# A change to a kernel

A Trainium2 kernel in Tile. Each change is traced through the code before it is run; then its result is given, and at the end why.

## The inputs

The reference program's inputs, by name, type and shape:

~~~text
L0_attn_x: float32 [8, 512, 128]
L0_attn_W_q: float32 [128, 128]
L0_attn_b_q: float32 [128]
L0_attn_W_k: float32 [128, 128]
L0_attn_b_k: float32 [128]
L0_attn_W_v: float32 [128, 128]
L0_attn_b_v: float32 [128]
L0_attn_W_o: float32 [128, 128]
L0_attn_b_o: float32 [128]
L0_attn_rel_k_table: float32 [5, 8]
L0_attn_rel_v_table: float32 [5, 8]
L0_ffn_Wqkv: float32 [6, 128, 3072]
L0_ffn_q_scale: float32 [6, 64]
L0_ffn_k_scale: float32 [6, 64]
L0_ffn_Wo: float32 [6, 1024, 128]
L0_ffn_ln_g: float32 [6, 128]
L0_ffn_ln_b: float32 [6, 128]
L0_ffn_W1: float32 [6, 128, 682]
L0_ffn_b1: float32 [6, 682]
L0_ffn_W2: float32 [6, 341, 128]
L0_ffn_b2: float32 [6, 128]
~~~

## The kernel

This version passes the check below.

~~~python
import math
from contextlib import ExitStack
import numpy as np
import concourse.bass as bass
import concourse.tile as tile
from concourse import mybir
from concourse._compat import with_exitstack
from concourse.masks import make_identity
F32 = mybir.dt.float32
F32R = mybir.dt.float32r
BF16 = mybir.dt.bfloat16
I32 = mybir.dt.int32
AF = mybir.ActivationFunctionType
ALU = mybir.AluOpType
AX = mybir.AxisListType
PSUM = bass.MemoryType.PSUM
P = 128
B, S, E = 8, 512, 128
NT = S // P
NEG = -1.0e30
AH, AD = 16, 8
VW = AH * (AD + 1) + 32 - (AD + 1)
INV = 1.0 / math.sqrt(AD)
PSA = (2, 3, 2)
GROUPS = (((0, 1, 2, 3),), ((0, 1), (2, 3)), ((0,), (1,), (2,), (3,)), ((0,), (1,), (2,), (3,)))
RING = 5
LAG = 4
READY = 13
ENG = dict(ou="A", qs="P", ks="P", mask="P", p6=9)
EARLY = ((6 * 44, 8, 9), (8 * 44 + 9, 2, 9))
DEPTH = 6
H, D = 16, 64
INNER = H * D
W = 32
ORDERS = (
    "p0 p1 v0 f s0 w2 + p2 f p3 q0 f f q1 s1 w2 k0 v1 w1 a0 r a1 w1 k1 v2 v3",
    "p0 s0 w2 p1 p2 v0 q0 f p3 f + f q1 s1 w2 k0 v1 w1 a0 r a1 w1 k1 v2 v3 f",
    "p0 p1 s0 w2 v0 v1 f p2 q0 q1 p3 s1 w2 k0 w1 + a0 r a1 w1 k1 v2 v3",
    "p0 p1 s0 w2 v0 f p2 q0 + q1 p3 v1 s1 w2 k0 w1 a0 r a1 w1 k1 v2 v3",
)
AHEAD = {17 - t: ("table", (t,)) for t in range(NT)}
AHEAD |= {28 - 3 * c: ("projection", (c,)) for c in range(4)}
PSB = (2, 6)
VAR = {'Z': '', 'N': '', 'C': '0', 'D': 0, 'hl': 'P', 'xl': 'P', 'fl': 'P', 'v': 'AAAA', 'q': 'AA', 'k': 'AA', 'pr': 'P', 'R5': 0, 'lo2': 'V'}
NW = P // W
QK_SCALE = 8.0
DFF = int(E * 4 * 2 / 3)
FCH = [(c, min(P, DFF - c)) for c in range(0, DFF, P)]
LN_EPS = 1e-5
LATE = ((slice(0, E // 2), 0), (slice(E // 2, E), 1))
RSQRT = float(0x5F3759DF)
def rsqrt(nc, y, x, t, s=None):
    v = nc.vector
    v.tensor_scalar(y.bitcast(I32), x.bitcast(I32), -0.5, RSQRT, ALU.mult, ALU.add)
    v.tensor_mul(t, x, y)
    v.tensor_mul(t, t, y)
    if s is None:
        v.scalar_tensor_tensor(t, t, -10 / 3, t, ALU.add, ALU.mult)
    else:
        v.tensor_scalar_add(s, t, -10 / 3)
        v.tensor_mul(t, t, s)
    v.scalar_tensor_tensor(y, t, 5.0, y, ALU.add, ALU.mult)
    v.tensor_mul(t, x, y)
    v.scalar_tensor_tensor(t, t, -0.5 * (3 / 8) ** 3, y, ALU.mult, ALU.mult)
    v.scalar_tensor_tensor(y, t, 1.5 * (3 / 8), y, ALU.add, ALU.mult)
@with_exitstack
def kernel_body(ctx: ExitStack, tc: tile.TileContext, i: dict, out: bass.AP):
    nc = tc.nc
    const = ctx.enter_context(tc.tile_pool(name="const", bufs=1))
    state = ctx.enter_context(tc.tile_pool(name="state", bufs=1))
    ident = const.tile([P, P], F32, name="ident")
    make_identity(nc, ident)
    ident_b = const.tile([P, P], BF16, name="ident_b")
    nc.vector.tensor_copy(ident_b, ident)
    xt = state.tile([P, B, S + 1], F32, name="xt")
    nc.vector.memset(xt[:, :, 0:1], 0.0)
    spare = {}
    layers = local_layers(tc, i, ident, ident_b, xt, out, spare)
    rel_attention(tc, i, ident, ident_b, xt, out, layers, spare)
    for _ in layers:
        pass
@with_exitstack
def rel_attention(ctx: ExitStack, tc, i, ident, ident_b, xt, out, layers, spare):
    nc = tc.nc
    next(layers)
    cp = ctx.enter_context(tc.tile_pool(name="a_const", bufs=1))
    p2 = ctx.enter_context(tc.tile_pool(name="a_p2", bufs=2))
    p6 = ctx.enter_context(tc.tile_pool(name="a_p6", bufs=ENG["p6"]))
    p9 = ctx.enter_context(tc.tile_pool(name="a_p9", bufs=9))
    ps_e = ctx.enter_context(tc.tile_pool(name="a_e", bufs=PSA[1], space=PSUM))
    ps_t = ctx.enter_context(tc.tile_pool(name="a_t", bufs=PSA[2], space=PSUM))
    ps_o = ctx.enter_context(tc.tile_pool(name="a_o", bufs=1, space=PSUM))
    spare["pool"] = ps_t
    before = ExitStack()
    bp = before.enter_context(tc.tile_pool(name="a_before", bufs=2, side="right"))
    ps_s = before.enter_context(tc.tile_pool(name="a_s", bufs=PSA[0], space=PSUM, side="right"))
    work = {}
    def rows(x, b):
        return x[b].rearrange("(t p) e -> p t e", p=P)
    def fetch(b):
        x = bp.tile([P, NT, E], F32, name="a_x", bufs=1)
        nc.sync.dma_start(out=x, in_=rows(i["x"], b))
        work[b] = {"x": x, "own": [], "v": [], "kv": [], "q": [], "p": {}}
    def fetch_again(b):
        x = work[b]["x"] = p2.tile([P, NT, E], F32, name="a_res", bufs=1)
        nc.sync.dma_start(out=x, in_=rows(i["x"], b))
        nc.gpsimd.tensor_add(x, x, bias["o"].unsqueeze(1).to_broadcast([P, NT, E]))
    fetch(0)
    weights = cp.tile([P, 4 * E], F32, name="a_weights")
    nc.scalar.dma_start(out=weights, in_=i["a_weights"])
    wqkv, wo = weights[:, : 3 * E], weights[:, 3 * E :]
    given = p2.tile([P, 4 * E + 6 * AD], F32, name="a_biases", tag="a_held", bufs=1)
    nc.sync.dma_start(out=given, in_=i["a_biases"].partition_broadcast(P))
    bias = {n: given[:, k * E : (k + 1) * E] for k, n in enumerate("qkvo")}
    for k, n in enumerate(("k0", "k1", "k2", "v0", "v1", "v2")):
        bias[n] = bp.tile([P, E], F32, name=f"a_bias_{n}", bufs=1)
        nc.gpsimd.tensor_add(
            bias[n].rearrange("p (h d) -> p h d", d=AD),
            bias[n[0]].rearrange("p (h d) -> p h d", d=AD),
            given[:, 4 * E + k * AD : 4 * E + (k + 1) * AD]
            .unsqueeze(1)
            .to_broadcast([P, AH, AD]),
        )
    masks = p2.tile([P, 2 * (P + 1) + 1], F32, name="a_masks", tag="a_res", bufs=1)
    nc.scalar.dma_start(out=masks, in_=i["a_masks"])
    mask_b = bp.tile([P, P + 1], BF16, name="a_mask_b", bufs=1)
    nc.gpsimd.tensor_copy(mask_b, masks[:, : P + 1])
    mask = bp.tile([P, S], F32, name="a_mask", bufs=1)
    nc.gpsimd.memset(mask, 0.0)
    nc.gpsimd.tensor_copy(mask[:, S - P - 1 :], masks[:, : P + 1])
    first = cp.tile([P, 1], F32, name="a_first")
    nc.gpsimd.tensor_copy(first, masks[:, 2 * (P + 1) :])
    kept = [n % RING for n in range(B * NT - 2, B * NT)]
    qz = [
        (cp if n in kept else bp).tile([P, 4, 4, P], F32R, name=f"a_qz{n}", bufs=1)
        for n in range(RING)
    ]
    kTs = [
        (cp if n == (B - 1) % 2 else bp).tile([P, 4, S], F32R, name=f"a_kT{n}", bufs=1)
        for n in range(2)
    ]
    qs, ks = [], []
    for n in range(2):
        t = bp.tile([P, AH, 32], F32, name=f"a_qs{n}", bufs=1)
        nc.gpsimd.memset(t[:, :, 3 * AD :], 0.0)
        qs.append(t)
    for n in range(2):
        t = bp.tile([P, AH, 32], F32, name=f"a_ks{n}", bufs=1)
        nc.gpsimd.memset(t[:, :, 3 * AD :], 0.0)
        nc.gpsimd.memset(t[:, :, 3 * AD : 3 * AD + 2], 1.0)
        ks.append(t)
    vs = [cp.tile([P, NT, VW], F32, name=f"a_v{n}") for n in range(2)]
    for n in "qo":
        kept = cp.tile([P, E], F32, name=f"a_bias_{n}")
        nc.gpsimd.tensor_copy(kept, bias[n])
        bias[n] = kept
    xT = bp.tile([P, S + 1], F32, name="a_xT", bufs=1)
    nc.gpsimd.memset(xT[:, 0:1], 0.0)
    zero = bp.tile([P, 1], F32, name="a_zero", bufs=1)
    nc.gpsimd.memset(zero, 0.0)
    def clear(n):
        for g in range(4):
            rows_of_g = qz[n][:, g].rearrange("p j q -> p (j q)")
            if n:
                nc.scalar.copy(rows_of_g, zero.to_broadcast([P, S]))
            else:
                nc.vector.memset(rows_of_g.bitcast(F32), 0.0)
    def clear_values():
        for v in vs:
            nc.gpsimd.memset(v, 0.0)
            nc.gpsimd.memset(v[:, :, AD : AH * (AD + 1) : AD + 1], 1.0)
    def of_head(v, t):
        return v[:, t, : AH * (AD + 1)].rearrange("p (h d) -> p h d", d=AD + 1)[:, :, 0:AD]
    def heads(t):
        return t.rearrange("p (h d) -> p h d", d=AD)
    def wide(t):
        return t.unsqueeze(2).to_broadcast([P, AH, AD])
    def twice(t):
        return heads(t).unsqueeze(2).to_broadcast([P, AH, 2, AD])
    def turn(src):
        tr = ps_t.tile([P, 4, P], F32, name="a_turn_ps", tag="t")
        for g in range(4):
            nc.tensor.transpose(
                tr[:, g, :], src[:, 4 * g : 4 * g + 4, :].rearrange("p h r -> p (h r)"), ident
            )
        return tr
    latest = {}
    def norm(b):
        x = work[b]["x"]
        bn = bp.tile([P, NT, 6], F32, name="a_bn")
        mv = bp.tile([P, NT, 2], F32, name="a_mv")
        for t in range(NT):
            stats = nc.vector.bn_stats(bn[:, t, :], x[:, t, :])
            if t == 0 and latest:
                tc.add_manual_dep(
                    stats.ins,
                    latest["maxima"].ins.name,
                    mybir.DependencyInfo(mybir.DependencyClass.NoSync, mybir.DependencyReason.DATA),
                    reason="maxima first",
                )
            nc.vector.bn_aggr(mv[:, t, :], bn[:, t, :])
        var = bp.tile([P, NT], F32, name="a_var")
        nc.vector.tensor_scalar_add(var, mv[:, :, 1], LN_EPS)
        rstd = bp.tile([P, NT], F32, name="a_rstd")
        rsqrt(nc, rstd, var, bp.tile([P, NT], F32, name="a_rt"))
        for t in range(NT):
            nc.vector.tensor_scalar(
                x[:, t, :], x[:, t, :], mv[:, t, 0:1], rstd[:, t : t + 1], ALU.subtract, ALU.mult
            )
    def turn_x(b):
        tr = ps_t.tile([P, NT, P], F32, name="a_xn_ps", tag="t")
        for t in range(NT):
            nc.tensor.transpose(tr[:, t, :], work[b]["x"][:, t, :], ident)
        nc.scalar.copy(xT[:, 1 : S + 1], tr.rearrange("p t q -> p (t q)"))
        for r, c in LATE:
            nc.scalar.copy(xt[r, b, c : c + S], tr[r])
    def project(b, t):
        w = work[b]
        ps = ps_t.tile([P, 3, E], F32, name="a_tok_ps", tag="t")
        nc.tensor.matmul(
            ps.rearrange("p a e -> p (a e)"),
            lhsT=xT[:, 1 + t * P : 1 + (t + 1) * P],
            rhs=wqkv,
            start=True,
            stop=True,
        )
        ps1 = ps_t.tile([P, 2, E], F32, name="a_tok1_ps", tag="t")
        nc.tensor.matmul(
            ps1.rearrange("p a e -> p (a e)"),
            lhsT=xT[:, t * P : (t + 1) * P],
            rhs=wqkv[:, E:],
            start=True,
            stop=True,
        )
        q = bp.tile([P, E], F32, name="a_q")
        nc.vector.tensor_add(q, ps[:, 0, :], bias["q"])
        k0 = bp.tile([P, E], F32, name="a_k0", bufs=1)
        nc.vector.tensor_add(k0, ps[:, 1, :], bias["k0"])
        kv = bp.tile([P, 2, E], F32, name="a_kv", bufs=4)
        nc.scalar.copy(kv, ps[:, 1:3, :])
        kv1 = bp.tile([P, 2, E], F32, name="a_kv1", bufs=4)
        nc.scalar.copy(kv1, ps1)
        w["kv"].append((kv, kv1))
        qr, kr = qs[t % 2], ks[t % 2]
        hi = qr[:, :, 0 : 2 * AD].rearrange("p h (a d) -> p h a d", a=2)
        nc.scalar.copy(hi.bitcast(F32R), twice(q))
        (nc.gpsimd if ENG["qs"]=="P" else nc.vector).tensor_sub(qr[:, :, 2 * AD : 3 * AD].bitcast(F32R), heads(q), qr[:, :, 0:AD])
        hi = kr[:, :, 0 : 4 * AD].rearrange("p h (a d) -> p h a d", a=4)[:, :, 0:3:2, :]
        nc.scalar.copy(hi.bitcast(F32R), twice(k0))
        (nc.gpsimd if ENG["ks"]=="P" else nc.vector).tensor_sub(kr[:, :, AD : 2 * AD].bitcast(F32R), heads(k0), kr[:, :, 0:AD])
        w["q"].append(q)
    def own(b, t):
        w = work[b]
        q, (kv, kv1) = w["q"][t], w["kv"][t]
        k1 = bp.tile([P, E], F32, name="a_k1", tag="a_k1", bufs=1)
        k2 = bp.tile([P, E], F32, name="a_k2", bufs=1)
        nc.gpsimd.tensor_add(k1, kv1[:, 0, :], bias["k1"])
        nc.gpsimd.tensor_add(k2, kv[:, 0, :], bias["k2"])
        s = p9.tile([P, 3, AH], F32, name="a_s", bufs=12)
        nc.gpsimd.tensor_mul(k1, k1, q)
        nc.gpsimd.tensor_mul(k2, k2, q)
        nc.vector.tensor_reduce(s[:, 1, :], heads(k1), AX.X, ALU.add)
        nc.vector.tensor_reduce(s[:, 2, :], heads(k2), AX.X, ALU.add)
        if t == 0:
            nc.vector.tensor_scalar_add(s[:, 1, :], s[:, 1, :], first)
        w["own"].append(s)
    def rows_of(b, t):
        return qz[(NT * b + t) % RING]
    def turn_q(b, t):
        q = bp.tile([P, 4, P], F32, name="a_qT", bufs=1)
        nc.scalar.copy(q.bitcast(F32R), turn(qs[t % 2]))
        for j in range(4):
            r = slice(32 * j, 32 * j + 32)
            nc.sync.dma_start(
                out=rows_of(b, t)[r, :, j, :].bitcast(F32), in_=q[r]
            )
    def turn_k(b, t):
        w = work[b]
        if t == 0:
            w["kT"] = kTs[b % 2]
        nc.scalar.copy(w["kT"][:, :, t * P : (t + 1) * P], turn(ks[t % 2]))
    def maxima(b, t, g):
        w = work[b]
        s = w["own"][t]
        n = (t + 1) * P
        m = {1: 4, 2: 2, 3: 1, 4: 1}[t + 1]
        first_key = max(t * P - 1, 0)
        width = n - first_key
        for j in range(0, 4, m):
            sc = ps_s.tile([P, S], F32, name="a_sc_ps")
            sc = sc[:, : m * n].rearrange("p (a k) -> p a k", a=m)
            if m > 1:
                nc.tensor.matmul(
                    sc[:, :, first_key:],
                    lhsT=ident_b,
                    rhs=mask_b[:, P + 1 - width :].unsqueeze(1).to_broadcast([P, m, width]),
                    start=True,
                    stop=False,
                    skip_group_check=True,
                )
            for a in range(m):
                nc.tensor.matmul(
                    sc[:, a, :],
                    lhsT=rows_of(b, t)[:, g, j + a, :],
                    rhs=w["kT"][:, g, :n],
                    start=m == 1,
                    stop=a == m - 1,
                    skip_group_check=True,
                )
            h = 4 * g + j
            if m > 1:
                latest["maxima"] = nc.vector.reduce_max(s[:, 0, h : h + m], sc, axis=AX.X)
            else:
                latest["maxima"] = nc.vector.tensor_tensor_reduce(
                    out=sc[:, 0, :],
                    in0=sc[:, 0, :],
                    in1=mask[:, S - n :],
                    scale=1.0,
                    scalar=-3.0e38,
                    op0=ALU.add,
                    op1=ALU.max,
                    accum_out=s[:, 0, h : h + 1],
                )
            yield
    def take_off(b, t):
        w = work[b]
        s = w["own"][t]
        nm = bp.tile([P, AH], F32, name="a_nm")
        nc.vector.tensor_reduce(
            nm, s.rearrange("p a h -> p h a"), AX.X, ALU.max, negate=True
        )
        parts = w["parts"] = bp.tile([P, 4, 2, 4], F32, name="a_parts")
        hi, lo = (parts[:, :, n, :].rearrange("p j g -> p g j") for n in range(2))
        of = nm.rearrange("p (g j) -> p g j", j=4)
        nc.vector.tensor_copy(hi.bitcast(F32R), of)
        nc.vector.tensor_sub(lo.bitcast(F32R), of, hi)
        s = s[:, 1:3, :]
        nc.gpsimd.tensor_add(s, s, nm.unsqueeze(1).to_broadcast([P, 2, AH]))
        nc.scalar.activation(s, s, AF.Exp, scale=INV)
    def turn_maxima(b, t):
        tr = ps_t.tile([32, P], F32, name="a_nm_ps", tag="t")
        nc.tensor.transpose(tr, work[b]["parts"].rearrange("p j r g -> p (j r g)"), ident)
        nmT = bp.tile([32, P], F32, name="a_nmT")
        nc.scalar.copy(nmT.bitcast(F32R), tr)
        for j in range(4):
            r = 32 * j + 3 * AD
            nc.sync.dma_start(
                out=rows_of(b, t)[r : r + 2, :, j, :].bitcast(F32),
                in_=nmT[8 * j : 8 * j + 8, :],
            )
    def value(b, t):
        w = work[b]
        kv, kv1 = w["kv"][t]
        nc.gpsimd.tensor_add(of_head(vs[b % 2], t), heads(kv[:, 1, :]), heads(bias["v0"]))
        v = p9.tile([P, E], F32, name="a_vo")
        v1 = bp.tile([P, E], F32, name="a_v1", tag="a_k1", bufs=1)
        s = w["own"][t]
        nc.gpsimd.tensor_add(v, kv1[:, 1, :], bias["v1"])
        nc.gpsimd.tensor_add(v1, kv[:, 1, :], bias["v2"])
        nc.gpsimd.tensor_mul(heads(v), heads(v), wide(s[:, 1, :]))
        nc.gpsimd.tensor_mul(heads(v1), heads(v1), wide(s[:, 2, :]))
        nc.gpsimd.tensor_add(v, v, v1)
        nc.gpsimd.tensor_add(s[:, 0, :], s[:, 1, :], s[:, 2, :])
        w["v"].append(v)
    def exponentials(b, t, g, c):
        w = work[b]
        ps = ps_e.tile([P, 4, P], F32, name="a_st_ps")
        nc.tensor.matmul(
            ps.rearrange("p j q -> p (j q)"),
            lhsT=w["kT"][:, g, c * P : (c + 1) * P],
            rhs=rows_of(b, t)[:, g].rearrange("p j q -> p (j q)"),
            start=True,
            stop=True,
        )
        pr = w["p"][t, g, c] = p6.tile([P, 4, P], F32, name="a_p")
        nc.scalar.activation(pr, ps, AF.Exp, scale=INV)
        n = {t: P, t - 1: 1}.get(c, 0)
        if n:
            nc.gpsimd.affine_select(
                out=pr[:, :, :n],
                in_=pr[:, :, :n],
                pattern=[[0, 4], [1, n]],
                compare_op=ALU.is_ge,
                fill=0.0,
                base=(t - c) * P - 2,
                channel_multiplier=-1,
            )
    def product(b, t, groups):
        w = work[b]
        if groups[0] == 0:
            w["o"] = ps_o.tile([P, 4, P], F32, name="a_o_ps")
        o = w["o"]
        for g in groups:
            for c in range(t + 1):
                pr = w["p"].pop((t, g, c))
                for j in range(4):
                    h = (4 * g + j) * (AD + 1)
                    nc.tensor.matmul(
                        o[32 * j : 32 * j + 32, g, :],
                        lhsT=vs[b % 2][:, c, h : h + 32],
                        rhs=pr[:, j, :],
                        start=c == 0,
                        stop=c == t,
                        skip_group_check=True,
                    )
        if groups[-1] == 3:
            w["sum"] = p2.tile([P, 4, P], F32, name="a_ou")
            nc.scalar.copy(w["sum"], o)
    def join(b, t):
        w = work[b]
        s, v = w["own"][t], w["v"][t]
        tr = ps_t.tile([P, 4, P], F32, name="a_ou_ps", tag="t")
        for g in range(4):
            nc.tensor.transpose(tr[:, g, :], w["sum"][:, g, :], ident)
        got = tr.rearrange("p g (h d) -> p (g h) d", d=32)
        rs = p2.tile([P, AH], F32, name="a_rs")
        nc.vector.tensor_add(rs, got[:, :, AD], s[:, 0, :])
        nc.vector.reciprocal(rs, rs)
        nc.vector.tensor_add(heads(v), got[:, :, 0:AD], heads(v))
        nc.gpsimd.tensor_mul(heads(v), heads(v), wide(rs))
    def turn_joined(b):
        w = work[b]
        tr = ps_t.tile([P, NT, P], F32, name="a_oT_ps", tag="t")
        for t in range(NT):
            nc.tensor.transpose(tr[:, t, :], w["v"][t], ident)
        w["oT"] = p2.tile([P, NT, P], F32, name="a_oT", tag="a_held", bufs=1)
        nc.scalar.copy(w["oT"], tr)
    def give(b):
        w = work.pop(b)
        y = ps_t.tile([P, NT, E], F32, name="a_y_ps", tag="t")
        for t in range(NT):
            nc.tensor.matmul(y[:, t, :], lhsT=w["oT"][:, t, :], rhs=wo, start=True, stop=True)
        x = w["x"]
        nc.vector.tensor_add(x, x, y)
        nc.sync.dma_start(out=rows(out, b), in_=x)
    units = 44
    starts = (0, 4, 12, 28, units)
    due, exps = {}, {}
    def at(u, step, *args):
        due.setdefault(u, []).append((step, args))
    e = 0
    for b in range(B):
        u = units * b
        if b:
            at(u - 40, fetch, b)
        at(u - 34, norm, b)
        at(u - 23, turn_x, b)
        for t in range(NT):
            v = u + starts[t]
            at(v - 19, project, b, t)
            at(v - 13, own, b, t)
            at(v - 12, turn_q, b, t)
            at(v - 9, turn_k, b, t)
            v = u + starts[t + 1]
            at(v - 1, take_off, b, t)
            at(v + 6, turn_maxima, b, t)
            at(v + 7, value, b, t)
            e = max(e, v + READY)
            for groups in GROUPS[t]:
                for g in groups:
                    for c in range(t + 1):
                        exps[e] = b, t, g, c
                        e += 1
                at(e - 1 + LAG, product, b, t, groups)
            at(e + 5, join, b, t)
            if t == 2:
                at(e, fetch_again, b)
        at(e + 8, turn_joined, b)
        at(e + 12, give, b)
    at(units * B + 8, before.close)
    for start, step, count in EARLY:
        for n in range(count):
            at(start + step * n, next, layers)
    for n, u in enumerate((-19, -15, -7, 0, 5)):
        at(u, clear, n)
    at(-8, clear_values)
    def maxima_of(b):
        for t in range(NT):
            for g in range(4):
                yield from maxima(b, t, g)
    maxs = iter(())
    with tc.manual_schedule(engines={nc.tensor.engine}):
        for u in range(min(due), max(due) + 1):
            if u in exps:
                exponentials(*exps[u])
            todo = due.get(u, [])
            for step, args in todo:
                if step is product:
                    step(*args)
            b, k = divmod(u, units)
            if k == 0 and 0 <= b < B:
                maxs = maxima_of(b)
            next(maxs, None)
            for step, args in todo:
                if step is not product:
                    step(*args)
def local_layers(tc, i, ident, ident_b, xt, out, spare):
    with ExitStack() as ctx:
        yield from steps_of_layers(ctx, tc, i, ident, ident_b, xt, out, spare)
def steps_of_layers(ctx, tc, i, ident, ident_b, xt, out, spare):
    nc = tc.nc
    def pool(name, bufs, **kw):
        return ctx.enter_context(tc.tile_pool(name=name, bufs=bufs, reuse_waits="tile", **kw))
    wp = pool("b_w", 2, side="right")
    w1p = pool("b_w1", 1, side="right")
    w3p = pool("b_w3", 3, side="right")
    last = {}
    def eng(c):
        return nc.gpsimd if c == "P" else nc.vector
    def ecopy(c):
        return nc.scalar.copy if c == "A" else nc.vector.tensor_copy
    def in_turn(step):
        ins = step.ins
        if "any" in last:
            tc.add_manual_dep(
                ins,
                last["any"].name,
                mybir.DependencyInfo(mybir.DependencyClass.NoSync, mybir.DependencyReason.DATA),
                reason="one table at a time",
            )
        last["any"] = ins
    def split(hi, lo, x, lo_engine=None):
        nc.scalar.copy(hi, x)
        (lo_engine or nc.vector).tensor_sub(lo, x, hi.bitcast(F32))
    def root_tile(n):
        x = spare["pool"].tile([P, 2, n], F32, name="root_ps", tag=spare.get("tag", "t"))
        return x[:, 0], x[:, 1]
    def product(ps, lhs, rhs):
        (ah, al), (bh, bl) = lhs, rhs
        nc.tensor.matmul(ps, lhsT=ah, rhs=bh, start=True, stop=False)
        nc.tensor.matmul(ps, lhsT=ah, rhs=bl, start=False, stop=False)
        nc.tensor.matmul(ps, lhsT=al, rhs=bh, start=False, stop=True)
    def load(l):
        w = {}
        w["1"] = [p2.tile([P, 2 * DFF], F32R, name=f"w1_{k}", bufs=1) for k in ("hi", "lo")]
        for c in range(0, 2 * DFF, DFF):
            raw = wp.tile([P, DFF], F32, name="w1", tag="raw", bufs=2)
            nc.sync.dma_start(out=raw, in_=i["W1"][l, :, c : c + DFF])
            split(*(x[:, c : c + DFF] for x in w["1"]), raw)
        if VAR["D"]:
            raw = wp.tile([P, len(FCH), E], F32, name="w2", tag="raw", bufs=2)
        else:
            raw = w["2f"] = p2.tile([P, len(FCH), E], F32, name="w2", bufs=1)
        if VAR["D"]: w["2"] = [p2.tile([P, len(FCH), E], F32R, name=f"w2_{k}", bufs=1) for k in ("hi", "lo")]
        for n, (c, m) in enumerate(FCH):
            nc.sync.dma_start(out=raw[:m, n, :], in_=i["W2"][l, c : c + m, :])
        for n, (c, m) in enumerate(FCH if VAR["D"] else ()):
            split(*(x[:m, n] for x in w["2"]), raw[:m, n])
        w["g"] = p2.tile([P, 3], F32, name="wg")
        for n, k in enumerate(("ln_g", "ln_b", "b2")):
            nc.sync.dma_start(out=w["g"][:, n : n + 1], in_=i[k][l].unsqueeze(1))
        w["b1"] = p2.tile([P, 2, len(FCH)], F32, name="wb1")
        for a in range(2):
            for n, (c, m) in enumerate(FCH):
                nc.sync.dma_start(
                    out=w["b1"][:m, a, n : n + 1],
                    in_=i["b1"][l, a * DFF + c : a * DFF + c + m].unsqueeze(1),
                )
        return w
    def load_scales(l):
        sc = by_turns[l % 2].tile([P, 4, D], F32, name="wsc")
        nc.sync.dma_start(
            out=sc.rearrange("p a d -> p (a d)"), in_=i["scales"][l].partition_broadcast(P)
        )
        return sc
    def load_table(l, t):
        if t == 0:
            scales[l] = load_scales(l)
        rot = by_turns[l % 2].tile([P, 4, D], F32, name=f"wrot{t}")
        nc.sync.dma_start(out=rot, in_=i["trig"][:, :, t])
        nc.gpsimd.tensor_mul(rot, rot, scales[l])
        tables[l, t] = rot
    def load_projection(l, c):
        raw = wp.tile([P, 512], F32, name="wqk_raw", tag="raw", bufs=2)
        nc.sync.dma_start(out=raw, in_=i["Wqk"][l, c])
        hi = by_turns[l % 2].tile([P, 512], F32R, name=f"wqk_hi{c}")
        lo = by_turns[l % 2].tile([P, 512], F32R, name=f"wqk_lo{c}")
        split(hi, lo, raw)
        projections.setdefault((l, c // 2), []).append((hi, lo))
    def load_values(l):
        joint[l] = []
        for m in range(2):
            wv = wp.tile([P, 2, 2, P], F32, name="wv_raw", tag="raw", bufs=2)
            nc.sync.dma_start(out=wv, in_=i["WvT"][l, m])
            wo = wp.tile([P, 2, 2, E], F32, name="wo_raw", tag="raw", bufs=2)
            nc.sync.dma_start(out=wo, in_=i["Wo"][l, m])
            if l == 0:
                yield
            hi = w3p.tile([P, 2, 4, E], F32R, name="wvo_hi")
            lo = w3p.tile([P, 2, 4, E], F32R, name="wvo_lo")
            joint[l] += [
                [x[:, j].rearrange("p g e -> p (g e)") for x in (hi, lo)] for j in range(2)
            ]
            banks = [
                spare["pool"].tile([P, 2, 2, P], F32, name="wvo_ps", tag=spare.get("tag", "t"))
                for _ in range(2)
            ]
            for j in range(2):
                for g in range(2):
                    for p, ps in enumerate(banks):
                        r = slice(D * p, D * p + D)
                        nc.tensor.matmul(
                            ps[:, j, g, :],
                            lhsT=wv[r, j, g, :],
                            rhs=wo[r, j, g, :],
                            start=True,
                            stop=True,
                        )
            for p, ps in enumerate(banks):
                split(hi[:, :, 2 * p : 2 * p + 2, :], lo[:, :, 2 * p : 2 * p + 2, :], ps)
            yield
            yield
    def shifted(b):
        hi = pq.tile([P, S], F32R, name="xs_hi")
        lo = pq.tile([P, S], F32R, name="xs_lo")
        split(hi, lo, xt[:, b, 0:S], eng(VAR["xl"]))
        return hi, lo
    def halves(xs, t):
        return [x[:, t * P : (t + 1) * P] for x in xs]
    def project(n, c):
        part, a = divmod(c, 2)
        l, b, t = tiles[n]
        if c == 0:
            ready[n] = {"ss": pq.tile([P, 2, H], F32, name="ss")}
        if a == 0:
            ready[n][part] = [
                pq.tile([P, H, 2, D // 2], F32, name="q", bufs=4),
                pq.tile([P, H, 2, D // 2], F32, name="rot", bufs=2),
                pq.tile([P, 2, H, D // 2], F32, name="sq"),
            ]
        q, v, sq = ready[n][part]
        xs, w, ss = streams[l, b], projections[l, part], ready[n]["ss"]
        cos, sin = (
            tables[l, t][:, 2 * part + m, :].rearrange("p (a d) -> p a d", a=2) for m in range(2)
        )
        def wide(x):
            return x.unsqueeze(1).to_broadcast([P, H, D // 2])
        ps = spare["qk"].tile([P, H, D // 2], F32, name="qk_ps", tag=spare.get("tag", "qk"))
        product(ps.rearrange("p h d -> p (h d)"), halves(xs, t), w[a])
        nc.vector.tensor_mul(q[:, :, a], ps, wide(cos[:, a, :]))
        nc.vector.tensor_mul(v[:, :, 1 - a], ps, wide(sin[:, 1 - a, :]))
        nc.scalar.activation(sq[:, a], ps, AF.Square)
        if a == 0:
            return
        adds = nc.vector if n < 2 else nc.gpsimd
        adds.tensor_add(q, q, v)
        if str(part) in VAR["C"]:
            nc.gpsimd.tensor_add(sq[:, 0], sq[:, 0], sq[:, 1])
            nc.vector.tensor_reduce(ss[:, part, :], sq[:, 0], AX.X, ALU.add)
        else:
            nc.vector.tensor_reduce(
                ss[:, part, :], sq.rearrange("p a h d -> p h a d"), AX.XY, ALU.add
            )
        ready[n][part] = q.rearrange("p h a d -> p h (a d)")
    def normalise(n):
        ss = ready[n]["ss"]
        x, t = root_tile(2 * H)
        r = pq.tile([P, 2, H], F32, name="rn")
        nc.vector.tensor_scalar_max(x, ss.rearrange("p m h -> p (m h)"), 1e-24)
        rsqrt(nc, r.rearrange("p m h -> p (m h)"), x, t, pq.tile([P, 2 * H], F32, name="rn_s"))
        for m in range(2):
            q = ready[n][m]
            scales_by = nc.vector if n < 2 else nc.gpsimd
            scales_by.tensor_mul(q, q, r[:, m, :].unsqueeze(2).to_broadcast([P, H, D]))
    def turn_q(n, c):
        if c == 0:
            turned[n] = {"q": p2.tile([P, H // 2, P], F32, name="qT")}
        turn(ready[n][0], c, turned[n]["q"], "q")
    def turn_k(n, c):
        t = tiles[n][2]
        turned[n]["k"] = keys[:, :, t * P : W + (t + 1) * P]
        turn(ready[n][1], c, turned[n]["k"][:, :, W : W + P], "k")
        if c == 1:
            del ready[n]
    def turn(q, c, dst, what):
        tr = ps_x.tile([P, 4, P], F32, name="qkT_ps", tag="x")
        for m in range(4):
            hp = 4 * c + m
            nc.tensor.transpose(
                tr[:, m, :], q[:, 2 * hp : 2 * hp + 2, :].rearrange("p h d -> p (h d)"), ident
            )
        ecopy(VAR[what][c])(dst[:, 4 * c : 4 * c + 4, :], tr)
    def scores(n, g):
        t = tiles[n][2]
        if g == 0:
            probs[n] = {
                "pr": p2.tile([P, 2, 2, NW, 2 * W], F32, name="pr", bufs=1),
                "mx": p2.tile([P, 2, 2, NW], F32, name="mx"),
                "sm": p2.tile([P, 2 * 2 * NW], F32, name="sm"),
            }
        pr, mx, sm = (probs[n][k] for k in ("pr", "mx", "sm"))
        qT, kT = turned[n]["q"], turned[n]["k"]
        mask = masks[:, 0 if t == 0 else 1].rearrange("p w k -> p (w k)")
        banks = [ps_sc.tile([P, NW, 2 * W], F32, name="sc_ps") for _ in range(2)]
        for ps in banks:
            nc.tensor.matmul(
                ps.rearrange("p w k -> p (w k)"),
                lhsT=ident_b,
                rhs=mask,
                start=True,
                stop=False,
                skip_group_check=True,
            )
        for w in range(NW):
            for j in range(4):
                for p, ps in enumerate(banks):
                    r = slice(D * p, D * p + D)
                    nc.tensor.matmul(
                        ps[32 * j : 32 * j + 32, w, :],
                        lhsT=qT[r, 4 * g + j, W * w : W * w + W],
                        rhs=kT[r, 4 * g + j, W * w : W * w + 2 * W],
                        start=False,
                        stop=w == NW - 1,
                        skip_group_check=True,
                    )
        for p, ps in enumerate(banks):
            nc.vector.tensor_reduce(mx[:, p, g], ps, AX.X, ALU.max, negate=True)
            for w in range(NW):
                m = (2 * p + g) * NW + w
                in_turn(
                    nc.scalar.activation(
                        pr[:, p, g, w, :],
                        ps[:, w, :],
                        AF.Exp,
                        bias=mx[:, p, g, w : w + 1],
                        accum_out=sm[:, m : m + 1],
                    ),
                )
        if g == 0:
            return
        del turned[n]
        flat = pr.rearrange("p a g w k -> p (a g w) k")
        nc.vector.reciprocal(sm, sm)
        eng(VAR["pr"]).tensor_mul(flat, flat, sm.unsqueeze(2).to_broadcast([P, 16, 2 * W]))
        pT = p2.tile([P, 2, 2, NW, 2, W], F32, name="pT", bufs=1)
        nc.vector.transpose(
            pT.rearrange("p a g w b q -> p (a g w b q)"), pr.rearrange("p a g w k -> p (a g w k)")
        )
        probs[n] = pT
    def values(n, j):
        l, b, t = tiles[n]
        if j == 0:
            valued[n] = [vp.tile([P, 2, 2, E], F32, name="vw") for _ in range(NW)]
        ps = ps_x.tile([P, 512], F32, name="v_ps", tag="x")
        product(ps, halves(streams[l, b], t), joint[l][j])
        v = p3.tile([P, 512], F32, name="v")
        ecopy(VAR['v'][j])(v, ps)
        for w in range(NW):
            nc.sync.dma_start(
                out=valued[n][w][32 * j : 32 * j + 32].rearrange("p a g e -> p (a g e)"),
                in_=v[W * w : W * w + W, :],
            )
    def attend(n, p):
        t, pT = tiles[n][2], probs[n]
        if p == 0:
            attended[n] = ps_x.tile([P, E], F32, name="y_ps", tag="x")
        y = attended[n]
        keys = [valued[n - 1][-1] if t else None, *valued[n]]
        for g in range(2):
            for half in range(2):
                for w in range(NW):
                    v = keys[w + half]
                    if v is None:
                        continue
                    nc.tensor.matmul(
                        y[W * w : W * w + W, :],
                        lhsT=pT[:, p, g, w, half, :],
                        rhs=v[:, p, g, :],
                        start=(p, g, half) == (0, 0, 0 if keys[w] is not None else 1),
                        stop=(p, g, half) == (1, 1, 1),
                    )
        if p == 0:
            return
        del probs[n]
        ys = p2.tile([P, E], F32, name="ys")
        nc.scalar.copy(ys, y)
        attended[n] = ys
    def add(n):
        l, b, t = tiles[n]
        yT = ps_x.tile([P, P], F32, name="yT_ps", tag="x")
        nc.tensor.transpose(yT, attended.pop(n), ident)
        for r, c in LATE:
            at = xt[r, b, c + t * P : c + (t + 1) * P]
            nc.vector.tensor_add(at, at, yT[r])
    def feed_forward(l, b, w):
        if l == DEPTH - 1:
            res = wp.tile([P, NT, E], F32, name="res", tag="raw", bufs=2)
            nc.sync.dma_start(out=res, in_=token_rows(b))
        xs = p1.tile([P, S], F32, name="fx")
        hi = p1.tile([P, S], F32R, name="fx_hi")
        lo = p1.tile([P, S], F32R, name="fx_lo", tag="fx_lo")
        split(hi, lo, xt[:, b, 0:S], eng(VAR["fl"]))
        yield
        mean = ps_x.tile([P, S], F32, name="mean_ps", tag="x")
        nc.tensor.matmul(mean, lhsT=ones, rhs=hi, start=True, stop=False)
        nc.tensor.matmul(mean, lhsT=ones, rhs=lo, start=False, stop=True)
        nc.vector.scalar_tensor_tensor(xs, mean, -1.0 / E, xt[:, b, 0:S], ALU.mult, ALU.add)
        sq = p1.tile([P, S], F32, name="fsq", tag="fx_lo")
        nc.scalar.activation(sq, xs, AF.Square)
        yield
        var = ps_x.tile([P, NT], F32, name="var_ps", tag="x")
        for t in range(NT):
            nc.tensor.matmul(
                var[:, t : t + 1],
                lhsT=sq[:, t * P : (t + 1) * P],
                rhs=mean_w[:, 0:1],
                start=True,
                stop=True,
            )
        ve, vt = root_tile(NT)
        nc.vector.tensor_scalar_add(ve, var, LN_EPS)
        rstd = p1.tile([P, NT], F32, name="rstd")
        rsqrt(nc, rstd, ve, vt, p1.tile([P, NT], F32, name="rstd_s"))
        parts = [p1.tile([P, NT], F32R, name=f"rstd_{n}") for n in ("hi", "lo")]
        nc.vector.tensor_copy(parts[0], rstd)
        nc.vector.tensor_sub(parts[1], rstd, parts[0].bitcast(F32))
        yield
        dg = [p3.tile([P, NT, P], F32R, name="dg", tag="h", bufs=3) for _ in range(2)]
        for n in range(2):
            nc.gpsimd.tensor_mul(
                dg[n],
                ident.unsqueeze(1).to_broadcast([P, NT, P]),
                parts[n].bitcast(F32).unsqueeze(2).to_broadcast([P, NT, P]),
            )
        wide = ps_x.tile([P, S], F32, name="rstd_ps", tag="x")
        for n in range(2):
            nc.tensor.matmul(
                wide,
                lhsT=ones,
                rhs=dg[n].rearrange("p t q -> p (t q)"),
                start=n == 0,
                stop=n == 1,
            )
        gain, bias = w["g"][:, 0:1], w["g"][:, 1:2]
        nc.vector.scalar_tensor_tensor(xs, xs, gain, wide, ALU.mult, ALU.mult)
        hi = p1.tile([P, S], F32R, name="fx_hi")
        lo = p1.tile([P, S], F32R, name="fx_lo", tag="fx_lo")
        nc.scalar.activation(hi, xs, AF.Identity, bias=bias)
        nc.vector.scalar_tensor_tensor(lo, xs, bias, hi.bitcast(F32), ALU.add, ALU.subtract)
        yield
        gates = []
        for n, (c, m) in enumerate(FCH):
            gate = ps_x.tile([P, S], F32, name="gate_ps", tag="x")
            product(gate[:m], [x[:, DFF + c : DFF + c + m] for x in w["1"]], (hi, lo))
            gates.append(gate)
        hidden = []
        for n, (c, m) in enumerate(FCH):
            h = p3.tile([P, S], F32, name="h", bufs=3)
            in_turn(
                nc.scalar.activation(
                    h[:m], gates[n][:m], AF.Gelu, bias=w["b1"][:m, 1, n : n + 1]
                ),
            )
            hidden.append(h)
        for n, (c, m) in enumerate(FCH):
            yield
            h = hidden[n]
            val = ps_x.tile([P, S], F32, name="val_ps", tag="x")
            product(val[:m], [x[:, c : c + m] for x in w["1"]], (hi, lo))
            nc.vector.scalar_tensor_tensor(
                h[:m], val[:m], w["b1"][:m, 0, n : n + 1], h[:m], ALU.add, ALU.mult
            )
            if not VAR["D"]:
                continue
            hh = p1.tile([P, S], F32R, name="hh", tag=("fx", "fsq", "fx_hi")[n])
            hl = p3.tile([P, S], F32R, name="hl", tag="h", bufs=4)
            split(hh[:m], hl[:m], h[:m], eng(VAR["hl"]))
            hidden[n] = (hh, hl)
        yield
        y = ps_x.tile([P, S], F32, name="f_ps", tag="x")
        for n, (c, m) in enumerate(() if VAR["D"] else FCH):
            nc.tensor.matmul(y, lhsT=w["2f"][:m, n, :], rhs=hidden[n][:m], start=n == 0, stop=n == len(FCH) - 1)
        for n, (c, m) in enumerate(FCH if VAR["D"] else ()):
            for k, (x, z) in enumerate(((0, 0), (0, 1), (1, 0))):
                nc.tensor.matmul(
                    y,
                    lhsT=w["2"][x][:m, n, :],
                    rhs=hidden[n][z][:m],
                    start=(n == 0 and k == 0),
                    stop=(n == len(FCH) - 1 and k == 2),
                )
        for r, c in LATE:
            at = xt[r, b, c : c + S]
            nc.vector.scalar_tensor_tensor(at, y[r], w["g"][r, 2:3], at, ALU.add, ALU.add)
        if l == DEPTH - 1:
            yield
            finish(b, res)
    def token_rows(b):
        return out[b].rearrange("(t p) e -> p t e", p=P)
    def finish(b, res):
        for r, c in LATE:
            tr = ps_x.tile([P, NT, E // 2], F32, name="fin_ps", tag="x")
            for t in range(NT):
                nc.tensor.transpose(
                    tr[:, t], xt[r, b, c + t * P : c + (t + 1) * P], ident[r, r]
                )
            nc.vector.tensor_add(res[:, :, r], res[:, :, r], tr)
        nc.sync.dma_start(out=token_rows(b), in_=res)
    tiles = [(l, b, t) for l in range(DEPTH) for b in range(B) for t in range(NT)]
    weights, scales, tables, projections, joint, streams = {}, {}, {}, {}, {}, {}
    by_turns = [w1p]
    ready, turned, probs, valued, attended = {}, {}, {}, {}, {}
    feeding, making = iter(()), iter(())
    def have(n):
        return 0 <= n < len(tiles)
    yield
    yield from load_values(0)
    for t in range(NT):
        load_table(0, t)
    yield
    for c in range(4):
        load_projection(0, c)
        if c % 2:
            yield
    first = ExitStack()
    spare["qk"] = first.enter_context(
        tc.tile_pool(name="b_qk", bufs=2, reuse_waits="tile", space=PSUM, side="right")
    )
    pq = pool("b_pq", 2, side="right")
    streams[0, 0] = shifted(0)
    yield
    for n in range(2):
        for c in range(4):
            project(n, c)
            if c == 3:
                normalise(n)
            yield
    by_turns.append(pool("b_w2", 1))
    cp = pool("b_const", 1)
    p1 = pool("b_p1", 1)
    p2 = pool("b_p2", 2)
    p3 = pool("b_p3", 3)
    vp = pool("b_vw", 9)
    first.close()
    ps_sc = pool("b_sc", PSB[0], space=PSUM)
    ps_x = pool("b_x", PSB[1], space=PSUM)
    spare.update(pool=ps_x, qk=ps_x, tag="x")
    mask_f = p1.tile([P, 2, NW, 2 * W], F32, name="mask_f", tag="fx_lo")
    nc.sync.dma_start(out=mask_f, in_=i["b_mask"])
    masks = cp.tile([P, 2, NW, 2 * W], BF16, name="masks")
    nc.vector.tensor_copy(masks, mask_f)
    keys = cp.tile([P, H // 2, W + S], F32, name="kT")
    nc.vector.memset(keys[:, :, 0:W], 0.0)
    ones = cp.tile([P, P], F32R, name="ones")
    nc.vector.memset(ones.bitcast(F32), 1.0)
    mean_w = cp.tile([P, 1], F32, name="mean_w")
    nc.vector.memset(mean_w, 1.0 / E)
    fetch_of = {"table": load_table, "projection": load_projection}
    with tc.manual_schedule(engines={nc.tensor.engine}):
        for n in range(-1, len(tiles) + 2):
            more = n > -1 and have(n + 2)
            if more:
                l, b, t = tiles[n + 2]
                if t == 0:
                    streams[l, b] = shifted(b)
            if n > -1 and have(n + 3) and tiles[n + 3][1:] == (0, 0):
                making = load_values(tiles[n + 3][0])
            l, left = divmod(n, B * NT)
            left = B * NT - left
            if n > -1 and left in AHEAD and l + 1 < DEPTH:
                step, args = AHEAD[left]
                fetch_of[step](l + 1, *args)
            for step in ORDERS[n % NT].split():
                kind, k = step[0], int(step[1:] or 0)
                if kind == "p" and more:
                    project(n + 2, k)
                    l, b, t = tiles[n + 2]
                elif kind == "r" and more:
                    normalise(n + 2)
                elif kind == "q" and have(n + 1):
                    turn_q(n + 1, k)
                elif kind == "k" and have(n + 1):
                    turn_k(n + 1, k)
                elif kind == "s" and have(n):
                    scores(n, k)
                elif kind == "v" and have(n):
                    values(n, k)
                elif kind == "a" and have(n - 1):
                    attend(n - 1, k)
                elif kind == "+" and have(n - 2):
                    add(n - 2)
                    l, b, t = tiles[n - 2]
                    if t == NT - 1:
                        if l not in weights:
                            weights[l] = load(l)
                        feeding = feed_forward(l, b, weights[l])
                elif kind == "f":
                    next(feeding, None)
                elif kind == "w":
                    if have(n + k) and tiles[n + k][1:] == (0, 0):
                        next(making, None)
        for _ in feeding:
            pass
def _constants():
    f = np.float32
    half = np.arange(0, D, 2, dtype=f)
    inv_freq = (f(1.0) / f(10000.0) ** (half / f(D))).astype(f)
    pos = np.arange(S, dtype=f)
    freqs = (pos[:, None] * inv_freq[None, :]).astype(f)
    base = ((half + f(0.4 * D)) / f(1.4 * D)).astype(np.float64)
    scale = base[None, :] ** ((pos - S // 2) / (W // 2)).astype(np.float64)[:, None]
    cos, sin = np.cos(freqs.astype(np.float64)), np.sin(freqs.astype(np.float64))
    both = lambda a, b: np.concatenate([a, b], -1)
    trig = np.stack(
        [
            both(cos * scale, cos * scale) * QK_SCALE,
            both(-sin * scale, sin * scale) * QK_SCALE,
            both(cos / scale, cos / scale),
            both(-sin / scale, sin / scale),
        ]
    )
    trig = trig.reshape(4, NT, P, D).transpose(2, 0, 1, 3).astype(f)
    i = np.arange(P)[:, None, None] % W
    w = np.arange(NW)[None, :, None]
    j = np.arange(2 * W)[None, None, :] - W
    band = (j > i) | (j < i - W) | (w < 0)
    start = band | ((w == 0) & (j < 0))
    b_mask = np.where(np.stack([start, band], 1), f(NEG), f(0.0)).astype(f)
    return trig, b_mask
def kernel(**inputs):
    import concourse.bacc as _bacc
    from concourse.bass_utils import run_bass_kernel_spmd as _run
    given = {k: np.ascontiguousarray(v) for k, v in inputs.items()}
    def side(*names):
        return np.concatenate([given[f"L0_attn_{n}"] for n in names], -1)
    trig, b_mask = _constants()
    q, k = np.arange(P)[:, None], np.arange(-1, P)[None, :]
    masked = [k > q - 2, q > np.arange(P + 1)[None, :] - 2, q == 0]
    arrays = {
        "x": given["L0_attn_x"],
        "a_weights": side("W_q", "W_k", "W_v", "W_o"),
        "a_biases": np.concatenate(
            [side("b_q", "b_k", "b_v", "b_o")]
            + [given[f"L0_attn_rel_{n}_table"][:3].reshape(-1) for n in "kv"]
        ),
        "a_masks": np.where(np.concatenate(masked, 1), np.float32(NEG), np.float32(0.0)),
        "trig": np.ascontiguousarray(trig),
        "b_mask": np.ascontiguousarray(b_mask),
    }
    for n in ("ln_g", "ln_b", "W1", "b1", "W2", "b2"):
        arrays[n] = given[f"L0_ffn_{n}"]
    scales = [given[f"L0_ffn_{n}_scale"] for n in "qk"]
    arrays["scales"] = np.concatenate(
        [x for s in scales for x in (s, s[:, D // 2 :], s[:, : D // 2])], -1
    )
    wqkv = given["L0_ffn_Wqkv"]
    qk = wqkv[:, :, : 2 * INNER].reshape(DEPTH, E, 2, H, 2, D // 2)
    arrays["Wqk"] = np.ascontiguousarray(
        qk.transpose(0, 2, 4, 1, 3, 5).reshape(DEPTH, 4, E, INNER // 2)
    )
    wv = wqkv[:, :, 2 * INNER :].reshape(DEPTH, E, 2, 2, 2, 2, D)
    arrays["WvT"] = np.ascontiguousarray(
        wv.transpose(0, 3, 5, 6, 4, 2, 1).reshape(DEPTH, 2, P, 2, 2, E)
    )
    wo = given["L0_ffn_Wo"].reshape(DEPTH, 2, 2, 2, 2, D, E)
    arrays["Wo"] = np.ascontiguousarray(
        wo.transpose(0, 2, 4, 5, 3, 1, 6).reshape(DEPTH, 2, P, 2, 2, E)
    )
    nc = _bacc.Bacc("TRN2", target_bir_lowering=False, num_devices=1)
    feeds, args = {}, {}
    for n, a in arrays.items():
        feeds[f"in_{n}"] = a
        args[n] = nc.dram_tensor(
            f"in_{n}", a.shape, mybir.dt.from_np(a.dtype), kind="ExternalInput"
        ).ap()
    out = nc.dram_tensor("out_0", (B, S, E), F32, kind="ExternalOutput").ap()
    with tile.TileContext(nc, schedule_with_timeline_sim=True) as tc:
        kernel_body(tc, args, out)
    r = _run(nc, [feeds], core_ids=[0])
    return r.results[0]["out_0"]
~~~

## The check

Each version is built for the chip and then run in the instruction-level simulator with its race detector on. The run must end, and the outputs must be finite and agree with the reference within bounds. A version can fail by a data race, a semaphore race, a deadlock, NaN or inf, wrong values, a read of memory that it has not written, or a refusal by the build. The simulator fills memory that was never written with NaN and refuses most reads of bytes that still belong to an earlier tile. Tile gives a tile its slot at its first write; tiles of one tag take their slots in the order in which the code first writes them, while other ready work may be reordered; a deadlock over slots is found when the kernel is built.

## Change 1, to the kernel above

~~~diff
--- before.py
+++ after.py
@@ -74,6 +74,7 @@
     nc.vector.tensor_copy(ident_b, ident)
     xt = state.tile([P, B, S + 1], F32, name="xt")
     nc.vector.memset(xt[:, :, 0:1], 0.0)
+    nc.vector.memset(xt[: E // 2, :, S:], 0.0)
     spare = {}
     layers = local_layers(tc, i, ident, ident_b, xt, out, spare)
     rel_attention(tc, i, ident, ident_b, xt, out, layers, spare)
@@ -109,7 +110,7 @@
     weights = cp.tile([P, 4 * E], F32, name="a_weights")
     nc.scalar.dma_start(out=weights, in_=i["a_weights"])
     wqkv, wo = weights[:, : 3 * E], weights[:, 3 * E :]
-    given = p2.tile([P, 4 * E + 6 * AD], F32, name="a_biases", tag="a_held", bufs=1)
+    given = p2.tile([P, 5 * E + 6 * AD], F32, name="a_biases", tag="a_held", bufs=1)
     nc.sync.dma_start(out=given, in_=i["a_biases"].partition_broadcast(P))
     bias = {n: given[:, k * E : (k + 1) * E] for k, n in enumerate("qkvo")}
     for k, n in enumerate(("k0", "k1", "k2", "v0", "v1", "v2")):
@@ -150,10 +151,10 @@
         nc.gpsimd.memset(t[:, :, 3 * AD : 3 * AD + 2], 1.0)
         ks.append(t)
     vs = [cp.tile([P, NT, VW], F32, name=f"a_v{n}") for n in range(2)]
-    for n in "qo":
-        kept = cp.tile([P, E], F32, name=f"a_bias_{n}")
-        nc.gpsimd.tensor_copy(kept, bias[n])
-        bias[n] = kept
+    kept = {n: cp.tile([P, E], F32, name=f"a_bias_{n}") for n in "qo"}
+    nc.gpsimd.tensor_copy(kept["q"], bias["q"])
+    nc.gpsimd.tensor_add(kept["o"], bias["o"], given[:, 4 * E + 6 * AD :])
+    bias |= kept
     xT = bp.tile([P, S + 1], F32, name="a_xT", bufs=1)
     nc.gpsimd.memset(xT[:, 0:1], 0.0)
     zero = bp.tile([P, 1], F32, name="a_zero", bufs=1)
@@ -867,6 +868,9 @@
             split(hh[:m], hl[:m], h[:m], eng(VAR["hl"]))
             hidden[n] = (hh, hl)
         yield
+        if l == DEPTH - 1:
+            finish(b, hidden, w["2f"], res)
+            return
         y = ps_x.tile([P, S], F32, name="f_ps", tag="x")
         for n, (c, m) in enumerate(() if VAR["D"] else FCH):
             nc.tensor.matmul(y, lhsT=w["2f"][:m, n, :], rhs=hidden[n][:m], start=n == 0, stop=n == len(FCH) - 1)
@@ -882,19 +886,30 @@
         for r, c in LATE:
             at = xt[r, b, c : c + S]
             nc.vector.scalar_tensor_tensor(at, y[r], w["g"][r, 2:3], at, ALU.add, ALU.add)
-        if l == DEPTH - 1:
-            yield
-            finish(b, res)
     def token_rows(b):
         return out[b].rearrange("(t p) e -> p t e", p=P)
-    def finish(b, res):
-        for r, c in LATE:
-            tr = ps_x.tile([P, NT, E // 2], F32, name="fin_ps", tag="x")
-            for t in range(NT):
-                nc.tensor.transpose(
-                    tr[:, t], xt[r, b, c + t * P : c + (t + 1) * P], ident[r, r]
+    def finish(b, hidden, w, res):
+        y = ps_x.tile([P, NT, E], F32, name="fin_ps", tag="x")
+        for t in range(NT):
+            for n, (c, m) in enumerate(FCH):
+                nc.tensor.matmul(
+                    y[:, t, :],
+                    lhsT=hidden[n][:m, t * P : (t + 1) * P],
+                    rhs=w[:m, n, :],
+                    start=n == 0,
+                    stop=False,
+                    skip_group_check=True,
                 )
-            nc.vector.tensor_add(res[:, :, r], res[:, :, r], tr)
+            for r, c in LATE:
+                nc.tensor.matmul(
+                    y[:, t, r],
+                    lhsT=xt[:, b, c + t * P : c + (t + 1) * P],
+                    rhs=ident[:, r],
+                    start=False,
+                    stop=True,
+                    skip_group_check=True,
+                )
+        nc.vector.tensor_add(res, res, y)
         nc.sync.dma_start(out=token_rows(b), in_=res)
     tiles = [(l, b, t) for l in range(DEPTH) for b in range(B) for t in range(NT)]
     weights, scales, tables, projections, joint, streams = {}, {}, {}, {}, {}, {}
@@ -1032,6 +1047,7 @@
         "a_biases": np.concatenate(
             [side("b_q", "b_k", "b_v", "b_o")]
             + [given[f"L0_attn_rel_{n}_table"][:3].reshape(-1) for n in "kv"]
+            + [given["L0_ffn_b2"][-1]]
         ),
         "a_masks": np.where(np.concatenate(masked, 1), np.float32(NEG), np.float32(0.0)),
         "trig": np.ascontiguousarray(trig),
~~~

### Trace

1. The diff, in order.
- `nc.vector.memset(xt[: E // 2, :, S:], 0.0)`: partitions 0-63, column 512 of each of 8 batches.
- `given` grows from 560 to 688 floats in tag `a_held`, one slot of `p2`.
- The `"qo"` loop becomes a dict `kept`. The `o` entry becomes `bias["o"]` plus `given[:, 560:]`, then `bias |= kept`.
- `feed_forward` at `l == 5` calls `finish(b, hidden, w["2f"], res)` and returns before `f_ps`.
- The old tail (`yield`, `finish(b, res)`) goes. The new `finish` uses one `ps_x` tile `fin_ps` [128, 4, 128].
- Host: `a_biases` gains `b2[-1]`.

2. Layout of `xt`. `LATE` gives rows 0-63 offset 0 and rows 64-127 offset 1. Token s therefore sits in column s for the lower rows and in column s+1 for the upper rows. `turn_x` writes `xt[r, b, c : c + S]`: lower columns 0-511, upper columns 1-512. The older memset covers column 0 of every row. Lower column 512 had no writer, and the old `finish` never read it.

3. Does the new `finish` read it? `lhsT=xt[:, b, c + t * P : c + (t + 1) * P]` takes all 128 rows. With c=1, t=0 it reads columns 1-128; t=1 reads 129-256; t=3 reads 385-512. The last read includes lower column 512, and NaN times a zero of `ident` would be NaN. The new memset writes exactly [64, 8, 1] there at kernel start, and no later write touches those bytes: `add` covers lower columns up to 511, as does the layer update. Tile orders the read after the memset. Closed by the memset line.

4. Values of the identity products. For r = 0:64, c=0, output[q, e] = sum over p of xt[p, b, t*128+q] * ident[p, e], which is row e at token t*128+q. Rows 64-127 meet zeros. For r = 64:128, c=1, row e column 1+t*128+q is again token t*128+q. Both halves match the old transposes. The off-diagonal inputs are finite: upper column 0 and lower column 512 are zero and the others are tokens. Operands are fp32 in SBUF from partition 0, K=128, M=128, N=64, and the output is PSUM fp32. Legal.

5. Accumulation bits in `fin_ps`. The tile is 4*128*4 = 2048 bytes, one bank. For t=0, n=0 has `start=True`: it clears the bank's bits on all four quadrants, overwrites columns 0-127 and sets their bits. n=1 and n=2 add. The identity matmuls with `start=False` write columns 0-63 and 64-127, whose bits are set, so they add. For t=1, n=0 clears the whole bank again. Does this damage t=0? The Trainium skill's PSUM page says only bits are cleared, not data, and t=0 gets no further matmul. t=3 ends the same way. Groups are strictly sequential, so no open group loses its sum. The stop on half-width pieces is covered by `skip_group_check=True`, and that page says `last_mm` has no observable effect on hardware.

6. The feed-forward product. DFF = int(1024/3) = 341, so FCH is (0,128), (128,128), (256,85). `lhsT=hidden[n][:m, t*P:(t+1)*P]` is [m, 128]; `rhs=w[:m, n, :]` is [m, 128]. The output is tokens by E, the transpose of the former `f_ps`. For n=2 both operands stop at row 85, which the `W2` DMA and the `h[:m]` writes fill. `VAR["D"]` is 0, so `w["2f"]` exists and `hidden` holds plain F32 tiles. Dtypes agree.

7. Is b2 of the last layer counted once? The skipped line added `w["g"][r, 2:3]`. It now reaches `kept["o"]`, then `fetch_again` adds `bias["o"]` to x for every token, and `give` writes x + y to `out`. `res` loads those rows, so res holds b2[5] once. Layers 0-4 still use their own column. The attention result feeding `xt` comes from `work[b]["x"]` normalised after `fetch`, not from `fetch_again`, so the extra bias does not leak into the stream: `turn_x` runs at u-23, while `fetch_again` replaces x after the t=2 exponentials. Closed.

8. Host and slices. 4*128 + 48 = 560, plus 128 gives 688, which equals `5 * E + 6 * AD`. `given[:, 4 * E + 6 * AD :]` is 128 wide and matches `kept["o"]`. The k/v relative slices end at 560, unchanged. The DMA fills all 688 columns before the GpSimd add.

9. Names. `kept` first is the list [0, 1] used by `qz`; the dict is bound after that use. `bias |= kept` rebinds in the same function, and nested functions see the same dict. Each dict tile has its own name (`a_bias_q`, `a_bias_o`), so two slots of `cp` as before.

10. Slot `a_held`. `a_oT` takes it after the last reader of `given`, the GpSimd add into `kept["o"]`, which stands early and depends on nothing late. No cycle.

11. Space. During attention the left pools come to about: 768 const, 16416 state, 33024 `cp`, 9024 `p2`, 18432 `p6`, 6912 `p9`, together 84576. Right: 50176 for the early layer pools and 65184 for `a_before`. The total is near 199936 bytes against about 208 KiB, about 13 KB free. The added 512 bytes fit.

12. Order and slots in `ps_x`. Formerly one `f_ps` and two `fin_ps` came after the `val_ps` tiles; now only one tile does. Its matmuls wait on `hidden` (vector), on `xt` (the vector adds of `add(n - 2)`, coded before `feed_forward` begins) and on `w2`. None of those waits on a later TensorE instruction. `res` still has its DMA load ahead of `tensor_add(res, res, y)`, which reads one PSUM tensor and one SBUF tensor with equal shapes. The store follows it.

13. Removed pieces. Who needed the last-layer write of `xt`? Only `finish`; `shifted` for a later layer does not exist after l=5. `return` ends the generator, and `next(feeding, None)` and the final `for _ in feeding` accept that. One `f` step fewer only finishes sooner.

14. Weighing. No fault was found. The riskiest new access is the c=1, t=3 read of lower column 512, closed by the new memset; next is the per-t `start=True` in a shared bank, closed by the sequential groups. The forecast is a pass.

Verdict before the run: it passes the check (chance of passing: 91 in 100).

### Result

The version passed the check.

## Why change 1 passed

A near version failed with a data race:

~~~text
PsumBankConflict: PSUM bank conflict (core 0): PE WRITE(fin_ps_55826) and the earlier PE WRITE(fin_ps_55826) both use PSUM bank 2, partitions 0-31, and nothing orders them: the earlier instruction is PE instruction #28565 and engine PE is only synchronized with PE instructions through #28505. PSUM collision: two Tensor Engine matmuls from different row tiles (stationary operands at SBUF partitions 0 and 64, tiling mode 64x128) write the same PSUM bank quadrant (partitions 0-127 and 0-127) without ordering. The PE array runs different row tiles of one tiling mode concurrently; on trn2 this is NRT error 1004 (PSUM_COLLISION) at 4 or more fp32 columns per matmul and silently wrong sums at 1-2 c [cut]
~~~

From that version to this one:

~~~diff
--- before.py
+++ after.py
@@ -75,4 +75,5 @@
     xt = state.tile([P, B, S + 1], F32, name="xt")
     nc.vector.memset(xt[:, :, 0:1], 0.0)
+    nc.vector.memset(xt[: E // 2, :, S:], 0.0)
     spare = {}
     layers = local_layers(tc, i, ident, ident_b, xt, out, spare)
@@ -890,6 +891,6 @@
     def finish(b, hidden, w, res):
         y = ps_x.tile([P, NT, E], F32, name="fin_ps", tag="x")
-        for n, (c, m) in enumerate(FCH):
-            for t in range(NT):
+        for t in range(NT):
+            for n, (c, m) in enumerate(FCH):
                 nc.tensor.matmul(
                     y[:, t, :],
@@ -897,17 +898,14 @@
                     rhs=w[:m, n, :],
                     start=n == 0,
-                    stop=n == len(FCH) - 1,
+                    stop=False,
                     skip_group_check=True,
                 )
-            if n == len(FCH) - 1:
-                break
-            r, c = LATE[n]
-            for t in range(NT):
+            for r, c in LATE:
                 nc.tensor.matmul(
                     y[:, t, r],
-                    lhsT=xt[r, b, c + t * P : c + (t + 1) * P],
-                    rhs=ident[r, r],
+                    lhsT=xt[:, b, c + t * P : c + (t + 1) * P],
+                    rhs=ident[:, r],
                     start=False,
-                    stop=False,
+                    stop=True,
                     skip_group_check=True,
                 )
~~~

It could most easily have broken where the identity products add both halves of `xt` into one bank. `fin_ps` is [128, 4, 128] fp32: 2048 bytes, one bank.

The near version used `lhsT=xt[r, b, ...]` with `rhs=ident[r, r]`: K=64 operands at partitions 0 and 64, two row tiles writing the same `y`. The message names exactly that: "different row tiles", tiling mode 64x128, bank 2, both writers `fin_ps`. The pair is a `LATE[1]` matmul against an earlier `LATE[0]` one, since only those stationary operands have 64 rows. The deciding rule stands in the message and on the Trainium skill's PSUM page: different row tiles may not access one bank at once, and software must order them.

Here `lhsT=xt[:, b, ...]` with `rhs=ident[:, r]` makes every identity operand start at partition 0 with K=128, and the `hidden` operands start there too, so there is no second row tile. The price is that c=1, t=3 reads lower-half column 512; `nc.vector.memset(xt[: E // 2, :, S:], 0.0)` writes it.

The loop order matters too (not run alone). With n outside t, the starts for t=1 to 3 clear earlier groups' bits before their later products, which then overwrite. With t outside, each group ends before the next start.

The old `finish` also had 64-row operands, but gave each `r` its own `ps_x` tile, hence its own bank.

On a chip. No chip run of this version is shown, and a pass in the simulator leaves that open.

The trace in hindsight. The forecast was right. No step's conclusion is false. Step 7 misnames one thing: what feeds `xt` is not the attention result but the normalised input, which `turn_x` copies there. Steps 3, 4 and 5 decided it: the memset covers the one new column, the identity operands have K=128 from partition 0, and the four groups in the bank run one after another.

Step 4 set down the fact that avoids the conflict without naming the row-tile rule; step 14 ranks column 512 and `start=True` first and leaves that hazard out. The reasons are therefore incomplete.

Recounted: 688 columns and 2048 bytes for `fin_ps` agree. Step 11 is 32 bytes short in `cp`, because each tile of `vs` is padded from 2672 to 2688 bytes; the total is 199968 of about 212,800 bytes, about 12,900 free, so its conclusion stands. The run settles the unwritten-column and bias doubts in the simulator.

To carry over. When matmuls on different partition halves are merged into one PSUM tile, check the stationary operands' start partitions for distinct row tiles sharing a bank. If they are widened to all 128 rows, check that every newly read column was written, and that no `start=True` falls inside another open group.
